# A change to a kernel

A Trainium2 kernel in raw Bass. Each change is traced through the code before it is run; then its result is given, and at the end why.

## The inputs

From the reference program:

~~~python
kernel_name = 'mk_conv_seq_d4_conv_nchw512_r4_7381de'
~~~

The reference program's inputs, by name, type and shape:

~~~text
x: float32 [16, 128, 16, 16]
L0_conv_w1: float32 [16, 256]
L0_conv_b1: float32 [16]
L0_conv_w2: float32 [128, 16]
L0_conv_b2: float32 [128]
L1_conv_reduce_w: float32 [64, 128]
L1_conv_reduce_b: float32 [64]
L1_conv_dw_w: float32 [64, 1, 3, 3]
L1_conv_dw_b: float32 [64]
L1_conv_bn_gamma: float32 [64]
L1_conv_bn_beta: float32 [64]
L1_conv_bn_mean: float32 [64]
L1_conv_bn_var: float32 [64]
L1_conv_gate_w1: float32 [8, 64]
L1_conv_gate_b1: float32 [8]
L1_conv_gate_w2: float32 [64, 8]
L1_conv_gate_b2: float32 [64]
L1_conv_temperature: float32 [8, 1, 1]
L1_conv_post_w: float32 [128, 128]
L1_conv_post_b: float32 [128]
L2_conv_gamma: float32 [128]
L2_conv_beta: float32 [128]
L2_conv_w_qkv: float32 [384, 128]
L2_conv_b_qkv: float32 [384]
L2_conv_w_proj: float32 [128, 128]
L2_conv_b_proj: float32 [128]
L3_conv_Wq: float32 [128, 128, 3, 3]
L3_conv_Wk: float32 [128, 128, 3, 3]
L3_conv_Wv: float32 [128, 128, 3, 3]
L3_conv_Wc: float32 [128, 128, 3, 3]
L3_conv_gamma: float32 [128]
L3_conv_beta: float32 [128]
~~~

## The kernel

This version passes the check below. Parts that the changes do not touch are left out, as marked.

~~~python
from contextlib import ExitStack
import numpy as np
import concourse.bass as bass
from concourse import mybir
N, C, H, W = 16, 128, 16, 16
HW = H * W
PAIRS = N // 2
PX = 2 * HW
P = 128
CH = HW // P
HID0 = 2 * C // 16
MID = C // 2
HID1 = MID // 8
HEADS = 8
DH = C // HEADS
SLOT = 32
QUADS = HEADS * SLOT // P
TAPS = 9
PW = W + 2
GC = C // 32
GPX = P // N
BATCH = 4
BATCHES = HW // GPX // BATCH
L2_SCALE = DH ** -0.5
L3_SCALE = float(1.0 / np.sqrt(np.float32(C)))
FAR = -1e30
STAGE = {1: 0, 3: 1, 4: 2, 5: 3, 6: 4, 7: 5, 9: 6, 10: 7, 11: 8, 13: 9, 14: 10, 15: 11, 16: 12, 17: 13, 18: 14,
         20: 15, 21: 16}
STAGES = 17
SLOTS = 3 * HEADS
TAPS_IN = [0, 0, 0, 1, 2, 2, 2, 2, 3, 1, 1, 1, 1, 1, 1, 0, 3, 1, 1, 1, 1, 1, 1, 0]
CONV_OUT = {7: 0, 14: 1, 22: 2}
TAPS_END = (2, 1, 3, 2)
LAG = 2
OUT_SLOT = 2 * HEADS + LAG
F32 = mybir.dt.float32
F32R = mybir.dt.float32r
ALU = mybir.AluOpType
ACT = mybir.ActivationFunctionType
X = mybir.AxisListType.X
SMALL = [("ident", P), ("lo_rows", 1), ("hi_rows", 1), ("one_row", 1), ("sign_b", 1),
         ("w1x", HID0), ("w1o", HID0), ("w2", C), ("b1", 1), ("b2", 1),
         ("reduce_w", MID), ("reduce_b", 1), ("dw", TAPS), ("dw_b", 1), ("bn_gamma", 1), ("bn_beta", 1),
         ("bn_mean", 1), ("bn_var", 1), ("gb1", 1), ("gb2", 1), ("bq", QUADS), ("bv", 1), ("bproj", 1),
         ("wproj", C),
         ("gw1", 2 * HID1), ("gw2", P), ("fwd", CH * 2 * P), ("mask1", P), ("mask3", P), ("group", P),
         ("mean_all", P), ("inv_aa", HW), ("inv_bb", HW), ("inv_ab", HW), ("even_a", HW), ("even_b", HW),
# ... lines 48 to 54 left out
SMALL_W = _o
FIRST_W = AT["gw1"][0]
def program(nc, x, small, convs, out):
    with ExitStack() as ctx:
        def sb(name, shape, dt=F32):
            return ctx.enter_context(nc.sbuf_tensor(name, shape, dt))
        def sem(name):
            return ctx.enter_context(nc.semaphore(name))
        cst = sb("cst", [P, SMALL_W])
        def c(name, rows=P, r0=0):
            a, b = AT[name]
            return cst[r0:r0 + rows, a:b]
# ... lines 67 to 76 left out
        pow_half = sb("pow_half", [P, N])
# ... lines 78 to 84 left out
        o0 = sb("o0", [P, 2, HW])
        diff0 = sb("diff0", [P, 2, HW])
# ... lines 87 to 154 left out
        pads_1 = v_flat.rearrange("p (e m h w) -> p e m h w", e=2, m=2, w=PW)
        pad_hi = [pads[:, 0, :, :, :], pads_1[:, 0, :, :, :]]
        pad_lo = [pads[:, 1, :, :, :], pads_1[:, 1, :, :, :]]
        qkv3 = [sb(n, [P, N * HW]) for n in ("q3", "k3", "v3")]
        nmax3 = sb("nmax3", [P, 2, BATCH])
        att3_sum = sb("att3_sum", [P, 2, BATCH])
        att3_inv = sb("att3_inv", [P, BATCH])
        logit3 = [prob[:, n, :, :].rearrange("p k x -> p (k x)") for n in range(2)]
        att3 = [x1[:, :, :].rearrange("p m x -> p (m x)"), x2[:, :, :].rearrange("p m x -> p (m x)")]
        att3_n = [x_in[:, :, :].rearrange("p m x -> p (m x)"), xn[:, :, :].rearrange("p m x -> p (m x)")]
        att3_t = [o0[:, :, :].rearrange("p m x -> p (m x)"), diff0[:, :, :].rearrange("p m x -> p (m x)")]
        v3_t = nmax2[:, :, :, :, :].rearrange("p s k q c -> p s (k q) c")
        w3 = qk[:, :, :, :].rearrange("p s q x -> p (s q x)")
        w3_hi, w3_lo = w3[:, 0:TAPS * C], w3[:, TAPS * C:2 * TAPS * C]
        virt = qkv3[0]
        act3 = qkv3[1]
        y = qkv3[2]
        stats3 = sb("stats3", [P, N, 6])
        msq3 = sb("msq3", [P, N, 2])
        tm3 = sb("tm3", [P, N])
        tmv3 = sb("tmv3", [P, N, 2])
        var3 = sb("var3", [P, N])
        rstd3 = sb("rstd3", [P, N])
        la = sb("la", [P, N])
        lma = sb("lma", [P, N])
        lb = sb("lb", [P, N])
        bank = [ctx.enter_context(nc.psum_tensor(f"bank{n}", [P, 512], F32)) for n in range(8)]
        FRONT = (0, 1)
        S_BANK = 2
        ST_BANK = (3, 4)
        O_BANK = (5, 6)
        H_BANK = (S_BANK, FRONT[1])
        CONV = 7
        def s_bank(n):
            if n < HEADS:
                return O_BANK[n % 2]
            return O_BANK[1] if n < HEADS + HEADS // 2 + LAG and n % 2 else S_BANK
        def s_before(n):
            return max([k + 1 for k in range(n) if s_bank(k) == s_bank(n)], default=0)
# ... lines 194 to 216 left out
        st_done, st_exp, pv_done, den_done, h_scaled = sem("st_done"), sem("st_exp"), sem("pv_done"), sem("den_done"), sem("h_scaled")
        o2_copied, ot_done, x2_res_done = sem("o2_copied"), sem("ot_done"), sem("x2_res_done")
        ht_done, ht_copied, proj_done, x3_done = sem("ht_done"), sem("ht_copied"), sem("proj_done"), sem("x3_done")
        x3_kept = sem("x3_kept")
        pad_hi_done, pad_lo_done, conv_done, conv_copied = sem("pad_hi_done"), sem("pad_lo_done"), sem("conv_done"), sem("conv_copied")
        dot3_done, v3t_done, logit3_done, nmax3_done = sem("dot3_done"), sem("v3t_done"), sem("logit3_done"), sem("nmax3_done")
        att3_exp, att3_inv_done, att3_scaled, att3t_done = sem("att3_exp"), sem("att3_inv_done"), sem("att3_scaled"), sem("att3t_done")
        att3t_copied, v3t_copied, virt_done, virt_copied = sem("att3t_copied"), sem("v3t_copied"), sem("virt_done"), sem("virt_copied")
        ln_chain, tot3_done, var3_done, rstd3_done, ln_ready = sem("ln_chain"), sem("tot3_done"), sem("var3_done"), sem("rstd3_done"), sem("ln_ready")
        act3_done, last_hi, last_lo, last_conv = sem("act3_done"), sem("last_hi"), sem("last_lo"), sem("last_conv")
        y_done, y_stored = sem("y_done"), sem("y_stored")
        def tiled(t):
            return t[:, :].rearrange("p (t n x) -> p n t x", n=N, x=GPX)
        def halves(t):
            return t[:, :, :].rearrange("p m (e k) -> p m e k", e=2)
        def after(eng, s, value):
            if not (isinstance(value, int) and value <= 0):
                eng.wait_ge(s, value)
        x_d = x.rearrange("n c h w -> c n (h w)")
        out_d = out.rearrange("n c h w -> c n (h w)")
        block = ctx.enter_context(nc.Block())
        @block.sync
        def _(sp):
            sp.dma_start(x_in[:, :, :], x_d[:, 0:2, :]).then_inc(x_loaded, 16)
            sp.dma_start(cst[:, 0:FIRST_W], small[:, 0:FIRST_W]).then_inc(cst_loaded, 16)
            sp.dma_start(cst[:, FIRST_W:], small[:, FIRST_W:]).then_inc(cst2_loaded, 16)
            def load_weights(k):
                if k:
                    sp.wait_ge(w_split, k)
                sp.dma_start(w_stage[:, :], convs[:, k * TAPS * C:(k + 1) * TAPS * C]).then_inc(wst_loaded, 16)
            def load_x(i):
                sp.wait_ge(xt_done, i)
                sp.wait_ge(o0_done, i)
                sp.wait_ge(sum_x_done, i)
                sp.wait_ge(diff0_done, i)
                sp.dma_start(x_in[:, :, :], x_d[:, bass.ds(2 * i, 2), :]).then_inc(x_loaded, 16)
            load_weights(0)
            load_weights(1)
            load_x(1)
            load_weights(2)
            load_weights(3)
            with sp.Fori(2, PAIRS) as i:
                load_x(i)
            with sp.Fori(0, PAIRS) as i:
                sp.wait_ge(y_done, i + 1)
                sp.dma_start(out_d[:, bass.ds(2 * i, 2), :], y[:, bass.ds(i * PX, PX)]
                             .rearrange("p (m x) -> p m x", m=2)).then_inc(y_stored, 16)
            sp.wait_ge(y_stored, 16 * PAIRS)
        @block.gpsimd
        def _(pool):
            pool.memset(pow_half[:, :], -0.5).then_inc(pool_set, 1)
            pool.memset(red[:, :, :], 0.0).then_inc(pool_set, 1)
            pool.memset(pads[:, :, :, :, :].bitcast(F32), 0.0).then_inc(pool_set, 1)
# ... lines 270 to 272 left out
            pool.wait_ge(pool_set, 1)
            pool.tensor_tensor(bn_tmp[:, 1:2], bn_tmp[:, 0:1], pow_half[:, 0:1], ALU.pow).then_inc(bn_pow, 1)
            def split_weights(k, hi, lo):
                pool.wait_ge(wst_loaded, 16 * (k + 1))
                pool.tensor_copy(hi, w_stage[:, :]).then_inc(w_split_hi, 1)
                pool.wait_ge(w_split_hi, k + 1)
                pool.tensor_tensor(lo, w_stage[:, :], hi.bitcast(F32), ALU.subtract).then_inc(w_split, 1)
            def parts(k):
                return [t[:, k, :, :].rearrange("p t c -> p (t c)") for t in (w_hi, w_lo)]
            def stage(k, i):
                if k == 3:
                    pool.wait_ge(o0_scaled, 2 * i + 2)
                    pool.wait_ge(x_loaded, 16 * i + 16)
                    pool.tensor_tensor(diff0[:, :, :], x_in[:, :, :], o0[:, :, :], ALU.subtract).then_inc(diff0_done, 1)
                if k == 8:
                    pool.wait_ge(n2m_done, i + 1)
                    pool.tensor_tensor(rn[:, :], n2m[:, :], pow_half[:, 0:1], ALU.pow).then_inc(rn_done, 1)
                if k == 11:
                    pool.wait_ge(ab_copied, i + 1)
# ... lines 292 to 295 left out
                if k == 16:
                    pool.wait_ge(gvar_done, i + 1)
                    pool.tensor_tensor(grstd[:, :], gvar[:, :], pow_half[:, 0:2], ALU.pow).then_inc(grstd_done, 1)
            def residual(i):
                pool.wait_ge(x2_done, 2 * i + 2)
                after(pool, x3_done, 2 * i)
                pool.tensor_tensor(x2_res[:, :, :].rearrange("p m x -> p (m x)"),
                                   x2[:, :, :].rearrange("p m x -> p (m x)"),
                                   proj_bias[:, :].to_broadcast([P, PX]), ALU.add).then_inc(x2_res_done, 1)
            def keep(j):
                pool.wait_ge(pad_hi_done, 2 * j + 2)
                pool.tensor_copy(x3[:, bass.ds(j * PX, PX)],
                                 x3_pair[:, :, :].rearrange("p m x -> p (m x)")).then_inc(x3_kept, 1)
            def prob_low(j, n):
                pool.wait_ge(st_exp, 2 * HEADS * j + n + 1)
                if n >= 3:
                    pool.wait_ge(pv_done, 2 * HEADS * j + n - 2)
                pool.tensor_tensor(p_lo[:, n % 3, :, :], prob[:, n % 2, :, :], p_hi[:, n % 3, :, :].bitcast(F32),
                                   ALU.subtract).then_inc(p_split, 1)
            def slots(j, i=None, cj=None):
                before = not (isinstance(j, int) and j == 0)
                residual(j)
                for s in range(SLOTS):
                    if s == 3 and before:
                        keep(j - 1)
                    if s in (0, 4) and cj is None:
                        split_weights(1 + s // 4, *parts(1 + s // 4))
                    if s >= HEADS:
                        prob_low(j, s - HEADS)
                    if s in STAGE and i is not None:
                        stage(STAGE[s], i)
# ... lines 327 to 333 left out
            pool.wait_ge(vec_set, 6)
            slots(0, 1)
            with pool.Fori(2, PAIRS) as i:
                slots(i - 1, i, i - 2)
            slots(PAIRS - 1, None, PAIRS - 2)
            keep(PAIRS - 1)
            pool.wait_ge(pv_done, 2 * HEADS * PAIRS)
            pool.memset(v_flat.bitcast(F32), 0.0).then_inc(pool_set, 1)
            split_weights(3, w3_hi, w3_lo)
            pool.wait_ge(var3_done, 1)
            pool.tensor_tensor(rstd3[:, :], var3[:, :], pow_half[:, :], ALU.pow).then_inc(rstd3_done, 1)
        @block.scalar
        def _(act):
            def conv_copy(i, w):
                act.wait_ge(conv_done, 3 * i + w + 1)
                act.activation(tiled(qkv3[w])[:, bass.ds(2 * i, 2), :, :],
                               bank[CONV][:, :].rearrange("p (m t x) -> p m t x", m=2, x=GPX),
                               ACT.Copy).then_inc(conv_copied, 1)
            def stage(k, i):
                if k == 1:
# ... lines 354 to 357 left out
                if k == 2:
                    act.wait_ge(att0t_done, i + 1)
                    act.activation(att0_t[:, :, :], bank[0][:, 0:2 * C], ACT.Copy).then_inc(att0t_copied, 1)
                if k == 3:
                    act.wait_ge(o0_done, i + 1)
# ... lines 363 to 378 left out
                if k == 8:
                    act.wait_ge(dw_tap, TAPS * i + TAPS)
                    act.activation(xr[:, :], even[:, :], ACT.Relu, bias=bn_shift[:, :],
                                   scale=bn_scale[:, :], accum_out=sum_xr[:, :]).then_inc(xr_done, 1)
# ... lines 383 to 391 left out
                if k == 11:
                    act.wait_ge(dft_done, i + 1)
                    act.activation(ab[:, :, :], bank[0][:, 0:2 * P], ACT.Copy).then_inc(ab_copied, 1)
                if k == 12:
                    act.wait_ge(even_done, i + 1)
                    act.activation(even[:, :], bank[0][:, 0:HW], ACT.Copy).then_inc(even_copied, 1)
                    act.wait_ge(nmax1_done, i + 1)
                    act.activation(att1[:, :], logit1[:, :], ACT.Exp, bias=nmax1[:, :],
# ... lines 400 to 404 left out
            def o2_copy(j, m, half):
                act.wait_ge(pv_done, 2 * HEADS * j + HEADS * m + HEADS // 2 * (half + 1))
                after(act, ot_done, 2 * j + m)
                act.activation(o2[:, QUADS * half:QUADS * (half + 1), :].rearrange("p q x -> p (q x)"),
                               bank[O_BANK[half]][:, :], ACT.Copy).then_inc(o2_copied, 1)
            def h_copy(j, m):
                act.wait_ge(ht_done, 2 * j + m + 1)
                act.activation(h_c[:, m, :], bank[H_BANK[m]][:, 0:HW], ACT.Copy).then_inc(ht_copied, 1)
            def qk_high_parts(i, what):
                for q in range(QUADS):
# ... lines 415 to 422 left out
            def slots(j, i=None, cj=None):
                for s in range(SLOTS):
                    n = s - HEADS
                    if s == 1 and not (isinstance(j, int) and j == 0):
                        h_copy(j - 1, 1)
                    if n >= 0:
                        scores = bank[ST_BANK[n % 2]][:, :]
                        act.wait_ge(st_done, 2 * HEADS * j + n + 1)
                        if n >= 3:
                            act.wait_ge(pv_done, 2 * HEADS * j + n - 2)
                        act.activation(p_hi[:, n % 3, :, :], scores, ACT.Exp, scale=L2_SCALE)
                        if n >= 2:
                            act.wait_ge(p_split, 2 * HEADS * j + n - 1)
                        act.activation(prob[:, n % 2, :, :], scores, ACT.Exp, scale=L2_SCALE).then_inc(st_exp, 1)
                    if n == HEADS // 2 + LAG - 1 or n == HEADS + HEADS // 2 + LAG - 1:
                        o2_copy(j, n // HEADS, 0)
                    if n == HEADS + LAG - 1:
                        o2_copy(j, 0, 1)
                    if s == OUT_SLOT + 1:
                        h_copy(j, 0)
                    if s in CONV_OUT and cj is not None and not (i is None and CONV_OUT[s] == 2):
                        conv_copy(cj, CONV_OUT[s])
                    if s in STAGE and i is not None:
                        stage(STAGE[s], i)
                if i is not None:
                    qk_high_parts(i, "q")
                o2_copy(j, 1, 1)
                if i is not None:
                    qk_high_parts(i, "k")
# ... lines 452 to 458 left out
            slots(0, 1)
            with act.Fori(2, PAIRS) as i:
                slots(i - 1, i, i - 2)
            slots(PAIRS - 1, None, PAIRS - 2)
            h_copy(PAIRS - 1, 1)
            conv_copy(PAIRS - 2, 2)
            for w in range(3):
                conv_copy(PAIRS - 1, w)
            for b in range(BATCHES + 1):
                if b < BATCHES:
                    act.wait_ge(nmax3_done, b + 1)
                    if b >= 2:
                        act.wait_ge(att3_scaled, b - 1)
                    for g in range(BATCH):
                        act.activation(att3[b % 2][:, g * P:(g + 1) * P], logit3[b % 2][:, g * P:(g + 1) * P], ACT.Exp,
                                       bias=nmax3[:, b % 2, g:g + 1],
                                       accum_out=att3_sum[:, b % 2, g:g + 1]).then_inc(att3_exp, 1)
                    act.wait_ge(v3t_done, b + 1)
                    if b >= 2:
                        act.wait_ge(virt_done, b - 1)
                    act.activation(v3_t[:, b % 2, :, :], bank[2 + b % 2][:, :], ACT.Copy).then_inc(v3t_copied, 1)
                if b >= 1:
                    act.wait_ge(att3t_done, b)
                    act.activation(att3_t[(b - 1) % 2], bank[4 + (b - 1) % 2][:, :], ACT.Copy).then_inc(att3t_copied, 1)
            act.wait_ge(ln_ready, 1)
            with act.Fori(0, N) as n:
                act.activation(act3[:, bass.ds(n * HW, HW)].rearrange("p (t x) -> p t x", x=GPX),
                               tiled(virt)[:, bass.ds(n, 1), :, :], ACT.Relu, bias=lb[:, bass.ds(n, 1)],
                               scale=la[:, bass.ds(n, 1)]).then_inc(act3_done, 1)
        @block.vector
        def _(dve):
            dve.memset(ones_r[:, :].bitcast(F32), 1.0).then_inc(vec_set, 1)
            dve.wait_ge(cst_loaded, 16)
            dve.tensor_scalar(bn_tmp[:, 0:1], c("bn_var"), 1e-5, None, ALU.add).then_inc(vec_pre, 1)
            dve.tensor_scalar(neg_b2[:, :], c("b2"), -1.0, None, ALU.mult).then_inc(vec_set, 1)
            dve.tensor_scalar(neg_gb2[:, :], c("gb2"), -1.0, None, ALU.mult).then_inc(vec_set, 1)
            dve.tensor_scalar(bq_lo[:, :], c("bq"), c("lo_rows"), None, ALU.mult).then_inc(vec_set, 1)
            dve.tensor_tensor(bn_shift[:, :], c("dw_b"), c("bn_mean"), ALU.subtract).then_inc(vec_pre, 1)
            dve.wait_ge(bn_pow, 1)
            dve.tensor_tensor(bn_scale[:, :], bn_tmp[:, 1:2], c("bn_gamma"), ALU.mult).then_inc(vec_pre, 1)
            dve.wait_ge(vec_pre, 3)
            dve.scalar_tensor_tensor(bn_shift[:, :], bn_shift[:, :], bn_scale[:, :], c("bn_beta"),
                                     ALU.mult, ALU.add).then_inc(vec_set, 1)
            dve.wait_ge(bias_mm, 1)
            dve.tensor_tensor(proj_bias[:, :], bank[CONV][:, 0:1], c("bproj"), ALU.add).then_inc(vec_set, 1)
            dve.wait_ge(vec_set, 6)
            dve.wait_ge(pool_set, 7)
            def stage(k, i):
# ... lines 507 to 509 left out
                if k == 1:
# ... lines 511 to 513 left out
                    dve.wait_ge(att0_exp, 2 * i + 2)
                    dve.reciprocal(att0_inv[:, :], att0_sum[:, :]).then_inc(att0_inv_done, 1)
                if k == 2:
                    dve.wait_ge(x_loaded, 16 * i + 16)
                    dve.tensor_reduce(sum_x[:, :], x_in[:, :, :], X, ALU.add).then_inc(sum_x_done, 1)
                if k == 5:
                    dve.wait_ge(z0_exp, i + 1)
                    dve.tensor_scalar(z0p[:, :], z0[:, :], 1.0, None, ALU.add).then_inc(z0_chain, 1)
                    dve.wait_ge(z0_chain, 2 * i + 1)
                    dve.reciprocal(se[:, :], z0p[:, :]).then_inc(z0_chain, 1)
                    dve.wait_ge(z0_chain, 2 * i + 2)
                    dve.wait_ge(diff0_done, i + 1)
                    for m in range(2):
                        dve.scalar_tensor_tensor(x1[:, m, :], diff0[:, m, :], se[:, m:m + 1], o0[:, m, :],
                                                 ALU.mult, ALU.add).then_inc(x1_done, 1)
                if k in (6, 7, 8):
                    dve.wait_ge(red_copied, i + 1)
                    for t in range(3 * (k - 6), 3 * (k - 5)):
# ... lines 532 to 535 left out
                        else:
                            dve.wait_ge(dw_tap, TAPS * i + t)
                            dve.scalar_tensor_tensor(dwa, tap, wt, dwa, ALU.mult,
                                                     ALU.add).then_inc(dw_tap, 1)
                if k == 8:
                    dve.wait_ge(n2_done, i + 1)
# ... lines 542 to 644 left out
            def normalise(j, m):
                out_h = bank[S_BANK][:, :].rearrange("p (n w) -> p n w", w=SLOT)
                dve.wait_ge(ot_done, 2 * j + m + 1)
                dve.reciprocal(den2[:, :, :].rearrange("p k h -> p (k h)"), out_h[:, :, DH]).then_inc(den_done, 1)
                dve.wait_ge(den_done, 2 * j + m + 1)
                dve.tensor_tensor(h_t[:, :, :].rearrange("p k (h d) -> p (k h) d", d=DH), out_h[:, :, 0:DH],
                                  den2[:, :, :].rearrange("p k h -> p (k h)").unsqueeze(2)
                                  .to_broadcast([P, CH * HEADS, DH]), ALU.mult).then_inc(h_scaled, 1)
            def add_x2(j, m):
                dve.wait_ge(proj_done, 2 * j + m + 1)
                dve.wait_ge(x2_res_done, j + 1)
                after(dve, x3_kept, j)
                dve.tensor_tensor(x3_pair[:, m, :], bank[H_BANK[m]][:, HW:2 * HW], x2_res[:, m, :],
                                  ALU.add).then_inc(x3_done, 1)
            def pad(j, m):
                after(dve, conv_done, 3 * j)
                dve.wait_ge(x3_done, 2 * j + m + 1)
                x3_m = x3_pair[:, m, :].rearrange("p (h w) -> p h w", w=W)
                hi, lo = [t[0][:, m, 1:H + 1, 1:W + 1] for t in (pad_hi, pad_lo)]
                dve.tensor_copy(hi, x3_m).then_inc(pad_hi_done, 1)
                dve.wait_ge(pad_hi_done, 2 * j + m + 1)
                dve.tensor_tensor(lo, x3_m, hi.bitcast(F32), ALU.subtract).then_inc(pad_lo_done, 1)
            def slots(j, i=None):
                for s in range(SLOTS):
                    if s in (HEADS, 2 * HEADS):
                        join_max(j, s // HEADS - 1)
                    if s == 2 and not (isinstance(j, int) and j == 0):
                        add_x2(j - 1, 1)
                        pad(j - 1, 1)
                    if s < 2 * HEADS:
                        row_max(j, s)
                    if s == 3:
                        qk_low_parts(j, "k")
                    if s == 5:
                        values(j)
                    if s == OUT_SLOT:
                        normalise(j, 0)
                    if s == OUT_SLOT + 2:
                        add_x2(j, 0)
                    if s in STAGE and i is not None:
                        stage(STAGE[s], i)
                if i is not None:
                    qk_low_parts(i, "q")
                    pad(j, 0)
                normalise(j, 1)
# ... lines 690 to 694 left out
                slots(i - 1, i)
            slots(PAIRS - 1)
            add_x2(PAIRS - 1, 1)
            pad(PAIRS - 1, 0)
            pad(PAIRS - 1, 1)
            mask = c("mask3").unsqueeze(1).to_broadcast([P, BATCH, P])
            for b in range(BATCHES + 2):
                if b < BATCHES:
                    dve.wait_ge(dot3_done, b + 1)
                    if b >= 2:
                        dve.wait_ge(att3_exp, BATCH * (b - 1))
                    logits = logit3[b % 2].rearrange("p (g x) -> p g x", g=BATCH)
                    dve.scalar_tensor_tensor(logits, bank[b % 2][:, :].rearrange("p (g x) -> p g x", g=BATCH),
                                             L3_SCALE, mask, ALU.mult, ALU.add).then_inc(logit3_done, 1)
                    dve.wait_ge(logit3_done, b + 1)
                    dve.tensor_reduce(nmax3[:, b % 2, :], logits, X, ALU.max, negate=True).then_inc(nmax3_done, 1)
                a = b - 1
                if 0 <= a < BATCHES:
                    dve.wait_ge(att3_exp, BATCH * (a + 1))
                    after(dve, att3_scaled, a)
                    dve.reciprocal(att3_inv[:, :], att3_sum[:, a % 2, :]).then_inc(att3_inv_done, 1)
                    dve.wait_ge(att3_inv_done, a + 1)
                    if a >= 2:
                        dve.wait_ge(att3t_done, a - 1)
                    dve.tensor_tensor(att3_n[a % 2].rearrange("p (g x) -> p g x", g=BATCH),
                                      att3[a % 2].rearrange("p (g x) -> p g x", g=BATCH),
                                      att3_inv[:, :].unsqueeze(2).to_broadcast([P, BATCH, P]),
                                      ALU.mult).then_inc(att3_scaled, 1)
                a = b - 2
                if a >= 0:
                    dve.wait_ge(virt_done, a + 1)
                    dve.tensor_copy(virt[:, a * BATCH * P:(a + 1) * BATCH * P], bank[6 + a % 2][:, :]).then_inc(virt_copied, 1)
            dve.wait_ge(virt_copied, BATCHES)
            for n in range(N):
                dve.bn_stats(stats3[:, n, :], tiled(virt)[:, n, :, :]).then_inc(ln_chain, 1)
            k = N
            dve.wait_ge(ln_chain, k)
            dve.tensor_tensor(msq3[:, :, :], halves(stats3)[:, :, :, 1], halves(stats3)[:, :, :, 1],
                              ALU.mult).then_inc(ln_chain, 1)
            dve.wait_ge(ln_chain, k + 1)
            dve.scalar_tensor_tensor(halves(stats3)[:, :, :, 2], halves(stats3)[:, :, :, 2], 2.0 / HW,
                                     msq3[:, :, :], ALU.mult, ALU.add).then_inc(ln_chain, 1)
            dve.wait_ge(tot3_done, 1)
            dve.tensor_copy(tmv3[:, :, :].rearrange("p n k -> p (n k)"), bank[0][:, 0:2 * N]).then_inc(ln_chain, 1)
            dve.wait_ge(ln_chain, k + 3)
            dve.tensor_tensor(tm3[:, :], tmv3[:, :, 0], tmv3[:, :, 0], ALU.mult).then_inc(ln_chain, 1)
            dve.wait_ge(ln_chain, k + 4)
            dve.tensor_tensor(tm3[:, :], tmv3[:, :, 1], tm3[:, :], ALU.subtract).then_inc(ln_chain, 1)
            dve.wait_ge(ln_chain, k + 5)
            dve.tensor_scalar(var3[:, :], tm3[:, :], 1e-5, None, ALU.add).then_inc(var3_done, 1)
            dve.wait_ge(rstd3_done, 1)
            dve.tensor_scalar(la[:, :], rstd3[:, :], c("ln_gamma"), None, ALU.mult).then_inc(ln_chain, 1)
            dve.wait_ge(ln_chain, k + 6)
            dve.tensor_tensor(lma[:, :], tmv3[:, :, 0], la[:, :], ALU.mult).then_inc(ln_chain, 1)
            dve.wait_ge(ln_chain, k + 7)
            dve.tensor_scalar(lb[:, :], lma[:, :], -1.0, c("ln_beta"), ALU.mult, ALU.add).then_inc(ln_ready, 1)
            def split_act(i, s):
                dve.wait_ge(act3_done, 4 * i + 2 * s + 2)
                after(dve, last_conv, 2 * i + s - 1)
                r = act3[:, bass.ds((2 * i + s) * PX, PX)].rearrange("p (m h w) -> p m h w", m=2, w=W)
                for m in range(2):
                    dve.tensor_copy(pad_hi[s][:, m, 1:H + 1, 1:W + 1], r[:, m, :, :]).then_inc(last_hi, 1)
                dve.wait_ge(last_hi, 4 * i + 2 * s + 2)
                for m in range(2):
                    ins = dve.tensor_tensor(pad_lo[s][:, m, 1:H + 1, 1:W + 1], r[:, m, :, :],
                                            pad_hi[s][:, m, 1:H + 1, 1:W + 1].bitcast(F32), ALU.subtract)
                ins.then_inc(last_lo, 1)
            def add_residual(i, s):
                dve.wait_ge(last_conv, 2 * i + s + 1)
                dve.tensor_tensor(y[:, bass.ds((2 * i + s) * PX, PX)], bank[s][:, :],
                                  x3[:, bass.ds((2 * i + s) * PX, PX)], ALU.add).then_inc(y_done, 1)
            def last_round(i):
                split_act(i, 0)
                if not (isinstance(i, int) and i == 0):
                    add_residual(i - 1, 1)
                split_act(i, 1)
                add_residual(i, 0)
            dve.wait_ge(x3_kept, PAIRS)
            dve.wait_ge(conv_done, 3 * PAIRS)
            dve.wait_ge(pool_set, 8)
            last_round(0)
# ... lines 776 to 779 left out
        def _(pe):
# ... lines 781 to 974 left out
            def heads_t(j, m):
                pe.wait_ge(h_scaled, 2 * j + m + 1)
                for k in range(CH):
                    ins = tr(bank[H_BANK[m]][:, k * P:(k + 1) * P], h_t[:, k, :], ident)
                ins.then_inc(ht_done, 1)
            def project_out(j, m):
                pe.wait_ge(ht_copied, 2 * j + m + 1)
                mm(bank[H_BANK[m]][:, HW:2 * HW], c("wproj"), h_c[:, m, :], start=True, stop=True).then_inc(proj_done, 1)
            def convolve(j, t0, t1):
                for t in range(t0, t1):
                    if t == 0:
                        pe.wait_ge(pad_lo_done, 2 * j + 2)
                    elif t % TAPS == 0:
                        pe.wait_ge(conv_copied, 3 * j + t // TAPS)
                    conv_taps(t // TAPS, 0, bank[CONV][:, :], t % TAPS, t % TAPS + 1, conv_done)
            def slots(j, i=None, cj=None):
                before = not (isinstance(j, int) and j == 0)
                taps = 3 * TAPS - (sum(TAPS_END) if i is None else 0)
                for s in range(SLOTS):
                    n = s - HEADS
                    if n in (0, HEADS):
                        maxima_t(j, n // HEADS)
                    if n >= 0 and n % HEADS:
                        scores_t(j, n)
                    if n < HEADS:
                        scores(j, s)
                    if s == 1:
                        project(j, "v")
                    if s == 1 and before:
                        heads_t(j - 1, 1)
                    if s == 2 and before:
                        project_out(j - 1, 1)
                    if cj is not None:
                        convolve(cj, min(sum(TAPS_IN[:s]), taps), min(sum(TAPS_IN[:s + 1]), taps))
                    if n >= LAG:
                        values(j, n - LAG)
                    if s == OUT_SLOT:
                        result_t(j, 0)
                    if s == OUT_SLOT + 1:
                        heads_t(j, 0)
                    if s == OUT_SLOT + 2:
                        project_out(j, 0)
                    if s in STAGE and i is not None:
                        stage(STAGE[s], i)
                    if n in (0, HEADS):
                        scores_t(j, n)
                values(j, 2 * HEADS - 2)
                if i is not None:
                    project(i, "q")
                    values(j, 2 * HEADS - 1)
                    project(i, "k")
                    result_t(j, 1)
                    if cj is not None:
                        pe.wait_ge(conv_copied, 3 * cj + 3)
                else:
                    for k, step in enumerate((lambda: values(j, 2 * HEADS - 1), lambda: result_t(j, 1),
                                              lambda: heads_t(j, 1), lambda: project_out(j, 1))):
                        convolve(cj, taps, taps + TAPS_END[k])
                        taps += TAPS_END[k]
                        step()
                    pe.wait_ge(conv_copied, 3 * cj + 3)
            pe.wait_ge(cst_loaded, 16)
            mm(bank[CONV][:, 0:1], c("wproj"), c("bv"), start=True, stop=True).then_inc(bias_mm, 1)
# ... lines 1038 to 1041 left out
                project(0, what)
            slots(0, 1)
            pe.wait_ge(w_split, 3)
            with pe.Fori(2, PAIRS) as i:
                slots(i - 1, i, i - 2)
            slots(PAIRS - 1, None, PAIRS - 2)
            convolve(PAIRS - 1, 0, 3 * TAPS)
            pe.wait_ge(conv_copied, 3 * PAIRS)
            pe.wait_ge(x3_done, 2 * PAIRS)
            q3, k3, v3 = qkv3
            def dots(b):
                if b >= 2:
                    pe.wait_ge(logit3_done, b - 1)
                for g in range(BATCH):
                    px = slice((b * BATCH + g) * P, (b * BATCH + g + 1) * P)
                    ins = mm(bank[b % 2][:, g * P:(g + 1) * P], q3[:, px], k3[:, px], start=True, stop=True)
                ins.then_inc(dot3_done, 1)
                if b >= 2:
                    pe.wait_ge(v3t_copied, b - 1)
                for g in range(BATCH):
                    px = slice((b * BATCH + g) * P, (b * BATCH + g + 1) * P)
                    ins = tr(bank[2 + b % 2][:, g * C:(g + 1) * C], v3[:, px], ident)
                ins.then_inc(v3t_done, 1)
            for b in range(BATCHES + 2):
                if b < BATCHES:
                    dots(b)
                a = b - 2
                if a >= 0:
                    pe.wait_ge(att3t_copied, a + 1)
                    pe.wait_ge(v3t_copied, a + 1)
                    if a >= 2:
                        pe.wait_ge(virt_copied, a - 1)
                    for g in range(BATCH):
                        ins = mm(bank[6 + a % 2][:, g * P:(g + 1) * P], v3_t[:, a % 2, g, :],
                                 att3_t[a % 2][:, g * P:(g + 1) * P], start=True, stop=True)
                    ins.then_inc(virt_done, 1)
                a = b - 1
                if 0 <= a < BATCHES:
                    pe.wait_ge(att3_scaled, a + 1)
                    if a >= 2:
                        pe.wait_ge(att3t_copied, a - 1)
                    for g in range(BATCH):
                        ins = tr(bank[4 + a % 2][:, g * P:(g + 1) * P], att3_n[a % 2][:, g * P:(g + 1) * P], ident)
                    ins.then_inc(att3t_done, 1)
            pe.wait_ge(ln_chain, N + 2)
            mm(bank[0][:, 0:2 * N], c("mean_all"), halves(stats3)[:, :, 0, 1:3], start=True, stop=False)
            mm(bank[0][:, 0:2 * N], c("mean_all"), halves(stats3)[:, :, 1, 1:3], start=False, stop=True).then_inc(tot3_done, 1)
            pe.wait_ge(ln_ready, 1)
            pe.wait_ge(w_split, 4)
            def last_convs(i):
                for s in range(2):
                    pe.wait_ge(last_lo, 2 * i + s + 1)
                    after(pe, y_done, 2 * i + s - 1)
                    conv_taps(3, s, bank[s][:, :], 0, TAPS, last_conv)
# ... lines 1096 to 1098 left out
def constants():
    t = {"ident": np.eye(P, dtype=np.float32)}
    r = np.arange(P)
    t["mask1"] = np.where(r[:, None] // HID1 == r[None, :] // HID1, 0.0, FAR)
    t["mask3"] = np.where(r[:, None] % GPX == r[None, :] % GPX, 0.0, FAR)
    t["group"] = np.where(r[:, None] // GC == r[None, :] // GC, 0.5 / GC, 0.0)
    t["mean_all"] = np.full((P, P), 0.5 / P)
    half = [(0, 0), (0, W // 2), (H // 2, 0), (H // 2, W // 2)]
    pairs, seen = [], set(half)
    for u in range(H):
        for v in range(W):
            if (u, v) not in seen:
                pairs.append((u, v))
# ... lines 1112 to 1131 left out
_OUT = ((N, C, H, W), "float32")
def kernel(**inputs):
# ... lines 1134 to 1175 left out
    ap = {k: nc.dram_tensor(k, v.shape, _mybir.dt.from_np(v.dtype), kind="ExternalInput").ap()
          for k, v in arrays.items()}
    out = nc.dram_tensor("out", _OUT[0], _mybir.dt.from_np(_np.dtype(_OUT[1])), kind="ExternalOutput").ap()
# ... lines 1179 to 1182 left out
~~~

## The check

Each version is built for the chip and then run in the instruction-level simulator with its race detector on. The run must end, and the outputs must be finite and agree with the reference within bounds. A version can fail by a data race, a semaphore race, a deadlock, NaN or inf, wrong values, a read of memory that it has not written, or a refusal by the build. The simulator fills memory that was never written with NaN and refuses most reads of bytes that still belong to an earlier tile. The race detector takes semaphore waits and drains, with what follows from them, as order. Queue order serves between TensorE's matmuls and transposes, except in the row-tile case below; on another engine it does not order a compute instruction's write after an earlier compute instruction's read, whatever the distance. It also counts as data races, when nothing orders them, two engines on one PSUM bank and 32-partition quadrant, reads included; two matmuls from different row tiles of one tiling mode into one bank and quadrant; and two Pool instructions in which different Q7 cores both read or both write the same 16 partitions, the cores being counted from each operand's start partition. A wait on an engine's compute instruction covers its earlier compute instructions. Most reads of SBUF or PSUM bytes last written under another tensor's name are refused, padding included.

## Change 1, to the kernel above

~~~diff
--- before.py
+++ after.py
@@ -30,7 +30,9 @@
 SLOTS = 3 * HEADS
 TAPS_IN = [0, 0, 0, 1, 2, 2, 2, 2, 3, 1, 1, 1, 1, 1, 1, 0, 3, 1, 1, 1, 1, 1, 1, 0]
 CONV_OUT = {7: 0, 14: 1, 22: 2}
-TAPS_END = (2, 1, 3, 2)
+LN_GROUPS = (slice(0, 2), slice(2, N))
+TAPS_V = (2, 2, 1, 1, 1, 1, 1)
+TAPS_END = (1, 1, 3, 2)
 LAG = 2
 OUT_SLOT = 2 * HEADS + LAG
 F32 = mybir.dt.float32
@@ -38,6 +40,7 @@
 ALU = mybir.AluOpType
 ACT = mybir.ActivationFunctionType
 X = mybir.AxisListType.X
+XY = mybir.AxisListType.XY
 SMALL = [("ident", P), ("lo_rows", 1), ("hi_rows", 1), ("one_row", 1), ("sign_b", 1),
          ("w1x", HID0), ("w1o", HID0), ("w2", C), ("b1", 1), ("b2", 1),
          ("reduce_w", MID), ("reduce_b", 1), ("dw", TAPS), ("dw_b", 1), ("bn_gamma", 1), ("bn_beta", 1),
@@ -158,21 +161,21 @@
         qkv3 = [sb(n, [P, N * HW]) for n in ("q3", "k3", "v3")]
         nmax3 = sb("nmax3", [P, 2, BATCH])
         att3_sum = sb("att3_sum", [P, 2, BATCH])
-        att3_inv = sb("att3_inv", [P, BATCH])
+        att3_inv = sb("att3_inv", [P, 2, BATCH])
         logit3 = [prob[:, n, :, :].rearrange("p k x -> p (k x)") for n in range(2)]
         att3 = [x1[:, :, :].rearrange("p m x -> p (m x)"), x2[:, :, :].rearrange("p m x -> p (m x)")]
         att3_n = [x_in[:, :, :].rearrange("p m x -> p (m x)"), xn[:, :, :].rearrange("p m x -> p (m x)")]
-        att3_t = [o0[:, :, :].rearrange("p m x -> p (m x)"), diff0[:, :, :].rearrange("p m x -> p (m x)")]
+        sq3 = [o0[:, :, :].rearrange("p m x -> p (m x)"), diff0[:, :, :].rearrange("p m x -> p (m x)")]
         v3_t = nmax2[:, :, :, :, :].rearrange("p s k q c -> p s (k q) c")
         w3 = qk[:, :, :, :].rearrange("p s q x -> p (s q x)")
         w3_hi, w3_lo = w3[:, 0:TAPS * C], w3[:, TAPS * C:2 * TAPS * C]
-        virt = qkv3[0]
-        act3 = qkv3[1]
+        att3_t = qkv3[0]
+        virt = qkv3[1]
+        act3 = qkv3[0]
         y = qkv3[2]
-        stats3 = sb("stats3", [P, N, 6])
-        msq3 = sb("msq3", [P, N, 2])
+        sum3 = sb("sum3", [P, 2, 2, N])
         tm3 = sb("tm3", [P, N])
-        tmv3 = sb("tmv3", [P, N, 2])
+        tmv3 = sb("tmv3", [P, 2, N])
         var3 = sb("var3", [P, N])
         rstd3 = sb("rstd3", [P, N])
         la = sb("la", [P, N])
@@ -222,11 +225,14 @@
         dot3_done, v3t_done, logit3_done, nmax3_done = sem("dot3_done"), sem("v3t_done"), sem("logit3_done"), sem("nmax3_done")
         att3_exp, att3_inv_done, att3_scaled, att3t_done = sem("att3_exp"), sem("att3_inv_done"), sem("att3_scaled"), sem("att3t_done")
         att3t_copied, v3t_copied, virt_done, virt_copied = sem("att3t_copied"), sem("v3t_copied"), sem("virt_done"), sem("virt_copied")
+        sq3_done, sum3_done = sem("sq3_done"), sem("sum3_done")
         ln_chain, tot3_done, var3_done, rstd3_done, ln_ready = sem("ln_chain"), sem("tot3_done"), sem("var3_done"), sem("rstd3_done"), sem("ln_ready")
         act3_done, last_hi, last_lo, last_conv = sem("act3_done"), sem("last_hi"), sem("last_lo"), sem("last_conv")
         y_done, y_stored = sem("y_done"), sem("y_stored")
         def tiled(t):
             return t[:, :].rearrange("p (t n x) -> p n t x", n=N, x=GPX)
+        def batch(b):
+            return slice(b * BATCH * P, (b + 1) * BATCH * P)
         def halves(t):
             return t[:, :, :].rearrange("p m (e k) -> p m e k", e=2)
         def after(eng, s, value):
@@ -337,11 +343,19 @@
                 slots(i - 1, i, i - 2)
             slots(PAIRS - 1, None, PAIRS - 2)
             keep(PAIRS - 1)
-            pool.wait_ge(pv_done, 2 * HEADS * PAIRS)
+            for b in range(BATCHES):
+                pool.wait_ge(att3_inv_done, b + 1)
+                if b >= 2:
+                    pool.wait_ge(att3t_done, b - 1)
+                pool.tensor_tensor(att3_n[b % 2].rearrange("p (g x) -> p g x", g=BATCH),
+                                   att3[b % 2].rearrange("p (g x) -> p g x", g=BATCH),
+                                   att3_inv[:, b % 2, :].unsqueeze(2).to_broadcast([P, BATCH, P]),
+                                   ALU.mult).then_inc(att3_scaled, 1)
             pool.memset(v_flat.bitcast(F32), 0.0).then_inc(pool_set, 1)
             split_weights(3, w3_hi, w3_lo)
-            pool.wait_ge(var3_done, 1)
-            pool.tensor_tensor(rstd3[:, :], var3[:, :], pow_half[:, :], ALU.pow).then_inc(rstd3_done, 1)
+            for g, cols in enumerate(LN_GROUPS):
+                pool.wait_ge(var3_done, 1)
+                pool.tensor_tensor(rstd3[:, cols], var3[:, cols], pow_half[:, cols], ALU.pow).then_inc(rstd3_done, 1)
         @block.scalar
         def _(act):
             def conv_copy(i, w):
@@ -462,9 +476,9 @@
             slots(PAIRS - 1, None, PAIRS - 2)
             h_copy(PAIRS - 1, 1)
             conv_copy(PAIRS - 2, 2)
-            for w in range(3):
-                conv_copy(PAIRS - 1, w)
-            for b in range(BATCHES + 1):
+            conv_copy(PAIRS - 1, 0)
+            conv_copy(PAIRS - 1, 1)
+            for b in range(BATCHES + 2):
                 if b < BATCHES:
                     act.wait_ge(nmax3_done, b + 1)
                     if b >= 2:
@@ -473,18 +487,34 @@
                         act.activation(att3[b % 2][:, g * P:(g + 1) * P], logit3[b % 2][:, g * P:(g + 1) * P], ACT.Exp,
                                        bias=nmax3[:, b % 2, g:g + 1],
                                        accum_out=att3_sum[:, b % 2, g:g + 1]).then_inc(att3_exp, 1)
+                a = b - 2
+                if a >= 0:
+                    act.wait_ge(att3t_done, a + 1)
+                    act.activation(att3_t[:, batch(a)], bank[4 + a % 2][:, :], ACT.Copy).then_inc(att3t_copied, 1)
+            conv_copy(PAIRS - 1, 2)
+            for b in range(BATCHES + 1):
+                if b < BATCHES:
                     act.wait_ge(v3t_done, b + 1)
                     if b >= 2:
                         act.wait_ge(virt_done, b - 1)
                     act.activation(v3_t[:, b % 2, :, :], bank[2 + b % 2][:, :], ACT.Copy).then_inc(v3t_copied, 1)
-                if b >= 1:
-                    act.wait_ge(att3t_done, b)
-                    act.activation(att3_t[(b - 1) % 2], bank[4 + (b - 1) % 2][:, :], ACT.Copy).then_inc(att3t_copied, 1)
-            act.wait_ge(ln_ready, 1)
-            with act.Fori(0, N) as n:
+                a = b - 1
+                if a >= 0:
+                    act.wait_ge(virt_done, a + 1)
+                    if a >= 2:
+                        act.wait_ge(sum3_done, 2 * (a - 1))
+                    act.activation(sq3[a % 2], bank[6 + a % 2][:, :], ACT.Square).then_inc(sq3_done, 1)
+                    act.activation(virt[:, batch(a)], bank[6 + a % 2][:, :], ACT.Copy).then_inc(virt_copied, 1)
+            def affine_relu(n):
                 act.activation(act3[:, bass.ds(n * HW, HW)].rearrange("p (t x) -> p t x", x=GPX),
                                tiled(virt)[:, bass.ds(n, 1), :, :], ACT.Relu, bias=lb[:, bass.ds(n, 1)],
                                scale=la[:, bass.ds(n, 1)]).then_inc(act3_done, 1)
+            act.wait_ge(ln_ready, 1)
+            affine_relu(0)
+            affine_relu(1)
+            act.wait_ge(ln_ready, 2)
+            with act.Fori(2, N) as n:
+                affine_relu(n)
         @block.vector
         def _(dve):
             dve.memset(ones_r[:, :].bitcast(F32), 1.0).then_inc(vec_set, 1)
@@ -698,7 +728,7 @@
             pad(PAIRS - 1, 0)
             pad(PAIRS - 1, 1)
             mask = c("mask3").unsqueeze(1).to_broadcast([P, BATCH, P])
-            for b in range(BATCHES + 2):
+            for b in range(BATCHES + 1):
                 if b < BATCHES:
                     dve.wait_ge(dot3_done, b + 1)
                     if b >= 2:
@@ -709,45 +739,31 @@
                     dve.wait_ge(logit3_done, b + 1)
                     dve.tensor_reduce(nmax3[:, b % 2, :], logits, X, ALU.max, negate=True).then_inc(nmax3_done, 1)
                 a = b - 1
-                if 0 <= a < BATCHES:
+                if a >= 0:
                     dve.wait_ge(att3_exp, BATCH * (a + 1))
-                    after(dve, att3_scaled, a)
-                    dve.reciprocal(att3_inv[:, :], att3_sum[:, a % 2, :]).then_inc(att3_inv_done, 1)
-                    dve.wait_ge(att3_inv_done, a + 1)
                     if a >= 2:
-                        dve.wait_ge(att3t_done, a - 1)
-                    dve.tensor_tensor(att3_n[a % 2].rearrange("p (g x) -> p g x", g=BATCH),
-                                      att3[a % 2].rearrange("p (g x) -> p g x", g=BATCH),
-                                      att3_inv[:, :].unsqueeze(2).to_broadcast([P, BATCH, P]),
-                                      ALU.mult).then_inc(att3_scaled, 1)
-                a = b - 2
-                if a >= 0:
-                    dve.wait_ge(virt_done, a + 1)
-                    dve.tensor_copy(virt[:, a * BATCH * P:(a + 1) * BATCH * P], bank[6 + a % 2][:, :]).then_inc(virt_copied, 1)
-            dve.wait_ge(virt_copied, BATCHES)
-            for n in range(N):
-                dve.bn_stats(stats3[:, n, :], tiled(virt)[:, n, :, :]).then_inc(ln_chain, 1)
-            k = N
-            dve.wait_ge(ln_chain, k)
-            dve.tensor_tensor(msq3[:, :, :], halves(stats3)[:, :, :, 1], halves(stats3)[:, :, :, 1],
-                              ALU.mult).then_inc(ln_chain, 1)
-            dve.wait_ge(ln_chain, k + 1)
-            dve.scalar_tensor_tensor(halves(stats3)[:, :, :, 2], halves(stats3)[:, :, :, 2], 2.0 / HW,
-                                     msq3[:, :, :], ALU.mult, ALU.add).then_inc(ln_chain, 1)
-            dve.wait_ge(tot3_done, 1)
-            dve.tensor_copy(tmv3[:, :, :].rearrange("p n k -> p (n k)"), bank[0][:, 0:2 * N]).then_inc(ln_chain, 1)
-            dve.wait_ge(ln_chain, k + 3)
-            dve.tensor_tensor(tm3[:, :], tmv3[:, :, 0], tmv3[:, :, 0], ALU.mult).then_inc(ln_chain, 1)
-            dve.wait_ge(ln_chain, k + 4)
-            dve.tensor_tensor(tm3[:, :], tmv3[:, :, 1], tm3[:, :], ALU.subtract).then_inc(ln_chain, 1)
-            dve.wait_ge(ln_chain, k + 5)
-            dve.tensor_scalar(var3[:, :], tm3[:, :], 1e-5, None, ALU.add).then_inc(var3_done, 1)
-            dve.wait_ge(rstd3_done, 1)
-            dve.tensor_scalar(la[:, :], rstd3[:, :], c("ln_gamma"), None, ALU.mult).then_inc(ln_chain, 1)
-            dve.wait_ge(ln_chain, k + 6)
-            dve.tensor_tensor(lma[:, :], tmv3[:, :, 0], la[:, :], ALU.mult).then_inc(ln_chain, 1)
-            dve.wait_ge(ln_chain, k + 7)
-            dve.tensor_scalar(lb[:, :], lma[:, :], -1.0, c("ln_beta"), ALU.mult, ALU.add).then_inc(ln_ready, 1)
+                        dve.wait_ge(att3_scaled, a - 1)
+                    dve.reciprocal(att3_inv[:, a % 2, :], att3_sum[:, a % 2, :]).then_inc(att3_inv_done, 1)
+            for b in range(BATCHES):
+                if b >= 2:
+                    dve.wait_ge(tot3_done, b - 1)
+                for k, (source, ready) in enumerate(((bank[6 + b % 2][:, :], virt_done), (sq3[b % 2], sq3_done))):
+                    dve.wait_ge(ready, b + 1)
+                    dve.tensor_reduce(sum3[:, b % 2, k, :], source.rearrange("p (g n x) -> p n g x", n=N, x=GPX), XY,
+                                      ALU.add).then_inc(sum3_done, 1)
+            dve.wait_ge(tot3_done, BATCHES)
+            dve.tensor_copy(tmv3[:, :, :].rearrange("p k n -> p (k n)"), bank[0][:, 0:2 * N]).then_inc(ln_chain, 1)
+            dve.wait_ge(ln_chain, 1)
+            dve.tensor_tensor(tm3[:, :], tmv3[:, 0, :], tmv3[:, 0, :], ALU.mult).then_inc(ln_chain, 1)
+            dve.wait_ge(ln_chain, 2)
+            dve.scalar_tensor_tensor(var3[:, :], tmv3[:, 1, :], 1e-5, tm3[:, :], ALU.add, ALU.subtract).then_inc(var3_done, 1)
+            for g, cols in enumerate(LN_GROUPS):
+                dve.wait_ge(rstd3_done, g + 1)
+                dve.tensor_scalar(la[:, cols], rstd3[:, cols], c("ln_gamma"), None, ALU.mult).then_inc(ln_chain, 1)
+                dve.wait_ge(ln_chain, 2 * g + 3)
+                dve.tensor_tensor(lma[:, cols], tmv3[:, 0, cols], la[:, cols], ALU.mult).then_inc(ln_chain, 1)
+                dve.wait_ge(ln_chain, 2 * g + 4)
+                dve.tensor_scalar(lb[:, cols], lma[:, cols], -1.0, c("ln_beta"), ALU.mult, ALU.add).then_inc(ln_ready, 1)
             def split_act(i, s):
                 dve.wait_ge(act3_done, 4 * i + 2 * s + 2)
                 after(dve, last_conv, 2 * i + s - 1)
@@ -1045,48 +1061,57 @@
             with pe.Fori(2, PAIRS) as i:
                 slots(i - 1, i, i - 2)
             slots(PAIRS - 1, None, PAIRS - 2)
-            convolve(PAIRS - 1, 0, 3 * TAPS)
-            pe.wait_ge(conv_copied, 3 * PAIRS)
+            convolve(PAIRS - 1, 0, 2 * TAPS)
+            pe.wait_ge(conv_copied, 3 * PAIRS - 1)
             pe.wait_ge(x3_done, 2 * PAIRS)
             q3, k3, v3 = qkv3
-            def dots(b):
-                if b >= 2:
-                    pe.wait_ge(logit3_done, b - 1)
-                for g in range(BATCH):
-                    px = slice((b * BATCH + g) * P, (b * BATCH + g + 1) * P)
-                    ins = mm(bank[b % 2][:, g * P:(g + 1) * P], q3[:, px], k3[:, px], start=True, stop=True)
-                ins.then_inc(dot3_done, 1)
-                if b >= 2:
-                    pe.wait_ge(v3t_copied, b - 1)
-                for g in range(BATCH):
-                    px = slice((b * BATCH + g) * P, (b * BATCH + g + 1) * P)
-                    ins = tr(bank[2 + b % 2][:, g * C:(g + 1) * C], v3[:, px], ident)
-                ins.then_inc(v3t_done, 1)
+            def tile(b, g):
+                return slice((b * BATCH + g) * P, (b * BATCH + g + 1) * P)
+            taps = 2 * TAPS
             for b in range(BATCHES + 2):
                 if b < BATCHES:
-                    dots(b)
+                    if b >= 2:
+                        pe.wait_ge(logit3_done, b - 1)
+                    for g in range(BATCH):
+                        ins = mm(bank[b % 2][:, g * P:(g + 1) * P], q3[:, tile(b, g)], k3[:, tile(b, g)],
+                                 start=True, stop=True)
+                    ins.then_inc(dot3_done, 1)
+                if b < len(TAPS_V):
+                    convolve(PAIRS - 1, taps, taps + TAPS_V[b])
+                    taps += TAPS_V[b]
                 a = b - 2
                 if a >= 0:
-                    pe.wait_ge(att3t_copied, a + 1)
-                    pe.wait_ge(v3t_copied, a + 1)
-                    if a >= 2:
-                        pe.wait_ge(virt_copied, a - 1)
-                    for g in range(BATCH):
-                        ins = mm(bank[6 + a % 2][:, g * P:(g + 1) * P], v3_t[:, a % 2, g, :],
-                                 att3_t[a % 2][:, g * P:(g + 1) * P], start=True, stop=True)
-                    ins.then_inc(virt_done, 1)
-                a = b - 1
-                if 0 <= a < BATCHES:
                     pe.wait_ge(att3_scaled, a + 1)
                     if a >= 2:
                         pe.wait_ge(att3t_copied, a - 1)
                     for g in range(BATCH):
                         ins = tr(bank[4 + a % 2][:, g * P:(g + 1) * P], att3_n[a % 2][:, g * P:(g + 1) * P], ident)
                     ins.then_inc(att3t_done, 1)
-            pe.wait_ge(ln_chain, N + 2)
-            mm(bank[0][:, 0:2 * N], c("mean_all"), halves(stats3)[:, :, 0, 1:3], start=True, stop=False)
-            mm(bank[0][:, 0:2 * N], c("mean_all"), halves(stats3)[:, :, 1, 1:3], start=False, stop=True).then_inc(tot3_done, 1)
-            pe.wait_ge(ln_ready, 1)
+            pe.wait_ge(conv_copied, 3 * PAIRS)
+            for b in range(BATCHES + 3):
+                if b < BATCHES:
+                    if b >= 2:
+                        pe.wait_ge(v3t_copied, b - 1)
+                    for g in range(BATCH):
+                        ins = tr(bank[2 + b % 2][:, g * C:(g + 1) * C], v3[:, tile(b, g)], ident)
+                    ins.then_inc(v3t_done, 1)
+                a = b - 1
+                if 0 <= a < BATCHES:
+                    pe.wait_ge(att3t_copied, a + 1)
+                    pe.wait_ge(v3t_copied, a + 1)
+                    if a >= 2:
+                        pe.wait_ge(virt_copied, a - 1)
+                        pe.wait_ge(sum3_done, 2 * (a - 1))
+                    for g in range(BATCH):
+                        ins = mm(bank[6 + a % 2][:, g * P:(g + 1) * P], v3_t[:, a % 2, g, :], att3_t[:, tile(a, g)],
+                                 start=True, stop=True)
+                    ins.then_inc(virt_done, 1)
+                a = b - 3
+                if a >= 0:
+                    pe.wait_ge(sum3_done, 2 * a + 2)
+                    mm(bank[0][:, 0:2 * N], c("mean_all"), sum3[:, a % 2, :, :], start=(a == 0),
+                       stop=(a == BATCHES - 1)).then_inc(tot3_done, 1)
+            pe.wait_ge(ln_ready, 2)
             pe.wait_ge(w_split, 4)
             def last_convs(i):
                 for s in range(2):
@@ -1102,7 +1127,7 @@
     t["mask1"] = np.where(r[:, None] // HID1 == r[None, :] // HID1, 0.0, FAR)
     t["mask3"] = np.where(r[:, None] % GPX == r[None, :] % GPX, 0.0, FAR)
     t["group"] = np.where(r[:, None] // GC == r[None, :] // GC, 0.5 / GC, 0.0)
-    t["mean_all"] = np.full((P, P), 0.5 / P)
+    t["mean_all"] = np.full((P, P), 1.0 / (C * HW))
     half = [(0, 0), (0, W // 2), (H // 2, 0), (H // 2, W // 2)]
     pairs, seen = [], set(half)
     for u in range(H):
~~~

### Trace

1. The diff, in order.
- Constants: `LN_GROUPS` = columns 0:2 and 2:16; `TAPS_V` = (2,2,1,1,1,1,1), sum 9; `TAPS_END` = (1,1,3,2); `XY`.
- Buffers: `att3_inv` is doubled. `sq3` takes the bytes of `o0`/`diff0`, `att3_t` and `act3` are q3, and `virt` is k3. `sum3` is new and `tmv3` is reshaped; `stats3` and `msq3` go.
- New semaphores `sq3_done`, `sum3_done`; new helper `batch`.
- Pool: takes over the att3 scaling; `pv_done` wait removed; `rstd3` in two groups.
- Scalar: exp loop with the att3 transposed copies, `conv_copy(PAIRS-1, 2)`, then `v3_t` copies, Square and Copy out of banks 6/7, and the relu in two groups.
- Vector: reciprocals, then sums taken from bank 6/7 and from `sq3`, then statistics.
- TensorE: dots with conv taps and transposes, then v transposes, virt products, and totals in bank 0.
- `mean_all` becomes 1/(C*HW).

2. Tap counts. `BATCHES` = 256/8/4 = 8. For `i is None`, `taps` = 27 - 7 = 20, and `TAPS_END` adds 7, giving 27. Previously the sum was 8, so 19 + 8 = 27. In the new tail, `convolve(PAIRS - 1, 0, 18)` plus 9 taps over b=0..6 gives 27. Tap 18 waits for `conv_copied` 3*7+2 = 23, and the Scalar queue issues `conv_copy(7, 0)` and `conv_copy(7, 1)` before its exp loop, making 23. That count agrees.

3. Can the first new loop deadlock? TensorE b=2 waits `att3_scaled` 1. Pool b=0 waits `att3_inv_done` 1, which Vector raises at b=1 after `att3_exp` 4, and Scalar b=0 raises that after `nmax3_done` 1. Scalar b=2 needs `att3_scaled` 1 and then `att3t_done` 1, which TensorE raises in b=2. Middle trip b=5: TensorE waits `logit3_done` 4 and `att3_scaled` 4, while Scalar trip 3 needs only `nmax3_done` 4, `att3_scaled` 2 and `att3t_done` 2. Last trip b=9: a=7 needs `att3_scaled` 8 and `att3t_copied` 6, reachable from trip 7 of Scalar. Every wait points to earlier work.

4. Does `att3_t` in q3 overwrite queries still needed? Scalar writes `att3_t[:, batch(a)]` after `att3t_done` a+1. TensorE issued those transposes after dots 0..a+2, and its waits cover earlier matmuls, so batch a of q3 is already consumed. `virt` in k3 is written only in the second loop, after all dots. Relu into q3 follows `ln_ready`, which follows `tot3_done` 8 and hence all virt products. These reuses are ordered.

5. Do the Pool changes lose a needed order? The removed wait was `pv_done` before the memset of `v_flat`. Pool now reaches it after `att3_inv_done` 8, which follows Vector's wait on dots, issued by TensorE after every `values`. That covers the removed wait. `att3_inv` slot reuse: Vector at a=2 waits `att3_scaled` 1, so Pool has read slot 0. `att3_n` slot reuse waits `att3t_done` b-1. The operands are SBUF only, which Pool may touch.

6. Bank 7 holds the conv output and then virt products for odd a. TensorE waits `conv_copied` 24 before the second loop, after the Scalar copy of w=2. That copy precedes bank 7's first product.

7. Can the second loop deadlock? TensorE b=3 does product a=2, needing `virt_copied` 1 and `sum3_done` 2, then total a=0 on `sum3_done` 2. Vector b=2 waits `tot3_done` 1, raised there. Scalar a=2 waits `sum3_done` 2. At the last trip b=10, a=7 waits `sum3_done` 16, which Vector reaches after `tot3_done` 6. No cycle appears.

8. Are Scalar and Vector kept apart on banks 6 and 7? Scalar, for a=0:
`act.wait_ge(virt_done, a + 1)`, then `act.activation(sq3[a % 2], bank[6 + a % 2][:, :], ACT.Square)` and a Copy from the same bank.
Vector, for b=0, k=0: `dve.wait_ge(ready, b + 1)` with `ready` = `virt_done`, then `dve.tensor_reduce(... source ...)` with `source` = `bank[6 + b % 2][:, :]`. Both engines start on `virt_done` 1 and read bank 6 on all 128 partitions. The `sq3_done` wait comes only before Vector's second reduction, after the bank read is already issued. Scalar has no `sum3_done` wait at a=0 or a=1.

9. Does a later trip order them? At a=4 Scalar waits `virt_done` 5 and `sum3_done` 6, which covers Vector's sums through b=2 only. Vector b=4 waits `tot3_done` 3 and `virt_done` 5. Its bank 6 read and Scalar's Square and Copy from bank 6 for the same batch are unordered. At the last trip a=7, Scalar waits `sum3_done` 12 and Vector `tot3_done` 6: again both read bank 7 freely. The Trainium skill's PSUM page states that ScalarE and VectorE reads of one bank and quadrant collide, read against read included, and the check counts this as a data race. In the old code only Vector read banks 6/7 here.

10. Remaining places. TensorE's rewrite of bank 6 waits `virt_copied` a-1 and `sum3_done` 2(a-1), covering both readers. `sq3` reuse is covered by `sum3_done`. Bank 0 totals start at a=0 only, and Vector reads them after `tot3_done` 8. Variance: `(E2 + 1e-5) - mean^2`, with 1/(32768) = 1/(C*HW) matching. `ln_chain` counts: 1, 2, then 3, 4, 5, 6 against waits `2*g+3` and `2*g+4`, met. Pool's `var3_done` 1 precedes both groups. Relu pieces n=0,1 read `la`/`lb` columns 0:2 after `ln_ready` 1, the rest after 2.

11. The weighing. Values, counts and buffer reuse hold up in the printed lines. The fault is the shared read of banks 6 and 7 by Scalar and Vector in every one of the 8 batches, first at batch 0, both released by the same `virt_done`. Nothing found stops the run before that. The forecast is a PSUM bank conflict reported as a data race.

Verdict before the run: it fails with a data race (chance of passing: 4 in 100).

### Result

The version failed with a data race.

~~~text
PsumBankConflict: PSUM bank conflict (core 0): Activation READ(bank6) and the earlier DVE READ(bank6) both use PSUM bank 6, partitions 0-31, and nothing orders them: the earlier instruction is DVE instruction #690 and engine Activation is only synchronized with DVE instructions through #689.
Prior Instruction I-1792 : DVE TensorReduce wait:S[virt_done]>=1 out=[dt.float32@sum3_set:[[64, 128], [1, 16]]] in=[dt.float32@bank6_set:[[512, 128], [8, 16], [128, 4], [1, 8]]] op=AluOpType.add axis=AxisListType.XY  update:S[sum3_done]++1
Current Instruction I-993 : ACT Activation wait:S[virt_done]>=1 out=[dt.float32@o0_set:[[512, 128], [1, 512]]] in=[dt.float32@bank6_set:[[512, 128], [1, 512]], 0, 1, 0] func=ActivationFunctionType.Square  update:S[sq3_done]++1
~~~

## Trying a fix

Step 8 found it: Vector's `TensorReduce` #690 and Scalar's `Square` both read bank 6 after `virt_done` 1; only Vector's work through #689 is ordered. Step 9 extends it to every batch. Summing the `virt` copy after `virt_copied` leaves Scalar the only reader of banks 6 and 7.

~~~diff
--- before.py
+++ after.py
@@ -748,5 +748,5 @@
                 if b >= 2:
                     dve.wait_ge(tot3_done, b - 1)
-                for k, (source, ready) in enumerate(((bank[6 + b % 2][:, :], virt_done), (sq3[b % 2], sq3_done))):
+                for k, (source, ready) in enumerate(((virt[:, batch(b)], virt_copied), (sq3[b % 2], sq3_done))):
                     dve.wait_ge(ready, b + 1)
                     dve.tensor_reduce(sum3[:, b % 2, k, :], source.rearrange("p (g n x) -> p n g x", n=N, x=GPX), XY,
~~~

Vector leaves both banks, and `virt_copied` b+1 orders each sum after the Copy that feeds it. Scalar's Copy of a batch waits for no sum of that batch, so no cycle arises. The last wait, 8, also orders the final Copy before the relu through `tot3_done` and `ln_ready`, which `sq3_done` alone did not. The values are the same fp32 numbers. What remains is an order in the left-out lines that the earlier stop hid. Chance of passing: 88 in 100.

The patched version passed the check.

The run confirms that the patched version passes; it was not run on a chip. The patch cures the fault, and the split of Square, Copy and sums stays. It gives up the overlap of Vector's first sum with Scalar's reads. As Square is issued before Copy, the wait on `virt_copied` covers `sq3_done` too. That the last `virt_copied` wait was needed for the relu is shown by no run. The printed lines show no other place to mend.

## Why change 1 failed

Two engines may not use one PSUM bank and 32-partition quadrant unordered, reads included; the check and the Trainium skill's PSUM page both say so. Before the change only Vector read the virt products, so no second reader needed an order.

That page measured ScalarE-read with VectorE-read on one bank and quadrant raising `PSUM_COLLISION`, with mostly wrong data for colliding readers. This kernel's own chip behaviour is not run.

The trace in hindsight. Steps 8 and 9 decided it and hold: step 8 set the two waits side by side and saw what `sq3_done` guards, and step 9 recounted the later trips. The result confirms the conflict at batch 0; the later batches are not shown by the message, though the same lines govern them. The trace did not ask what orders Scalar's last Copy into `virt` before the relu; the patched version orders it.

To carry over. When a change makes a second engine read a PSUM bank that one engine used to evacuate alone, check that the two reads are ordered against each other, since a shared wait on the producing matmul releases both and ScalarE and VectorE reads of one bank and quadrant collide.
